# A change to a kernel

A Trainium2 kernel in raw Bass. Each change is traced through the code before it is run; then its result is given, and at the end why.

## The inputs

The reference program's inputs, by name, type and shape:

~~~text
x: float32 [8, 256, 256]
cond_2048: float32 [8, 512]
mask_BxSx1_fk1: float32 [8, 256, 1]
L0_cond_ln_g: float32 [256]
L0_cond_ln_b: float32 [256]
L0_cond_ada_w: float32 [768, 512]
L0_cond_ada_b: float32 [768]
L0_cond_in_proj_w: float32 [1024, 256]
L0_cond_conv_w: float32 [512, 4]
L0_cond_conv_b: float32 [512]
L0_cond_x_proj_w: float32 [96, 512]
L0_cond_dt_proj_w: float32 [512, 64]
L0_cond_dt_proj_b: float32 [512]
L0_cond_A_log: float32 [512, 16]
L0_cond_D_param: float32 [512]
L0_cond_out_proj_w: float32 [256, 512]
L1_cond_ln_w: float32 [256]
L1_cond_ln_b: float32 [256]
L1_cond_Wq: float32 [256, 256]
L1_cond_bq: float32 [256]
L1_cond_Wk: float32 [256, 256]
L1_cond_bk: float32 [256]
L1_cond_Wv: float32 [256, 256]
L1_cond_bv: float32 [256]
L1_cond_W_emb: float32 [512, 512]
L1_cond_b_emb: float32 [512]
L1_cond_ln2_w: float32 [256]
L1_cond_ln2_b: float32 [256]
L1_cond_W_out: float32 [256, 256]
L1_cond_b_out: float32 [256]
~~~

## The kernel

This version passes the check below. Parts that the changes do not touch are left out, as marked.

~~~python
from contextlib import ExitStack
import concourse.bass as bass
from concourse import mybir
F32 = mybir.dt.float32
BF16 = mybir.dt.bfloat16
ALU = mybir.AluOpType
ACT = mybir.ActivationFunctionType
AX = mybir.AxisListType
P = 128
NB, T, D, DI, N = 8, 256, 256, 512, 16
RANK, TAPS, HEADS = 64, 4, 8
DH = D // HEADS
KC = 512 // P
KD = D // P
DC = DI // P
TC = T // P
NQ = 4
UPC = N // NQ
U = DC * UPC
NU = NQ * T
# ... lines 21 to 23 left out
DBUF, XBUF = 10, 3
# ... lines 25 to 27 left out
ONES_ROW = RANK + 2 * N
# ... lines 29 to 31 left out
NROW = (4 * D + NB * T) // P
COLS = {}
_at = 0
for _name, _n in (("A_log", DC * N), ("conv_w", DC * TAPS), ("conv_b", DC), ("D_par", DC), ("ln_g", KD),
                  ("ln_b", KD), ("ada_b", 2 * KD), ("emb_b", 2 * KD), ("ln1_w", KD), ("ln1_b", KD), ("ln2_w", KD),
                  ("ln2_b", KD), ("mask", NB * TC),
                  ("bias_rows", 4 * D // P), ("mask_rows", NB * T // P)):
# ... lines 39 to 69 left out
def build(nc, a, out):
    ctx = ExitStack()
    with ctx:
# ... lines 73 to 78 left out
        def sem(name):
            return ctx.enter_context(nc.semaphore(name))
        par = sb("par", [P, NPAR])
        ident = sb("ident", [P, P])
# ... lines 83 to 85 left out
        wxp = sb("wxp", [P, DC, RANK + 2 * N])
        wdt = sb("wdt", [ONES_ROW + 1, DI])
        wo = sb("wo", [P, DC, D])
        wqkvo = sb("wqkvo", [P, 4, KD, D])
        ones3 = sbb("ones3", [SPLIT, T])
        rows3 = sbb("rows3", [SPLIT, 4 * D + NB * T])
# ... lines 92 to 105 left out
        xnT = sb("xnT", [P, KD, T])
        u = sb("u", [P, 2, DC, T])
        zs = sb("zs", [P, 2, TC, DI])
        xdbl = sb("xdbl", [ONES_ROW + 1, T])
        conv = sb("conv", [P, DC, T])
        wtap = sb("wtap", [P, TAPS - 1, KD, FOLD_N])
        vln = conv
        dt, dtu = sb("dt", [P, 2, DC, T]), sb("dtu", [P, 2, DC, T])
        Br, Cr = sb("Br", [P, N, T]), sb("Cr", [P, N, T])
        hs = sb("hs", [P, DBUF, NQ, T])
        yg = sb("yg", [P, DC, T])
        ygT = sb("ygT", [P, TC, DI])
        uD = sb("uD", [P, 2, T])
# ... lines 119 to 122 left out
        xT = sb("xT", [P, KD, T])
# ... lines 124 to 126 left out
        ke = sb("ke", [P, KD, T])
        vm = sb("vm", [P, TC, D])
        qT, kT = sb("qT", [P, KD, T]), sb("kT", [P, TC, D])
# ... lines 130 to 135 left out
        rows_dram = nc.dram_tensor("rows_split", (3, 4 * D + NB * T), BF16, kind="Internal").ap()
        bc_dram = nc.dram_tensor("bc_rows", (2, 2 * N, T), F32, kind="Internal").ap()
        ring = ps("ring", [P, 2, NQ, T])
        sums = ps("sums", [P, 2 * TC, P])
        YT, spare = sums[:, 0:TC, :], sums[:, TC:2 * TC, :]
        PX = ps("PX", [P, 2, T])
        PY = ps("PY", [P, 2, T])
        PZ = ps("PZ", [P, 2, T])
        wrow = hs[:, 1, 1:NQ, :]
        last_row = fin[:, 0, :]
        staged = hs[:, 5:10].rearrange("p s n t -> p (s n t)")
# ... lines 147 to 149 left out
        s_ld_ident = sem("ld_ident")
# ... lines 151 to 166 left out
        s_m0_ready = sem("m0_ready")
        s_gate8_ready = sem("gate8_ready")
        s_gate_stored = sem("gate_stored")
        s_split_step = sem("split_step")
        s_split_ready = sem("split_ready")
        s_split_stored = sem("split_stored")
        s_rows_ready = sem("rows_ready")
        s_st0_ready = sem("st0_ready")
        s_ve0_ready = sem("ve0_ready")
        s_rs0_ready = sem("rs0_ready")
        s_xhat_ready = sem("xhat_ready")
        s_xT_mm = sem("xT_mm")
        s_xn_ready = sem("xn_ready")
        s_xz_mm = sem("xz_mm")
        s_conv0_ready = sem("conv0_ready")
        s_tap_done = sem("tap_done")
        s_u_first = sem("u_first")
        s_u_ready = sem("u_ready")
        s_z_ready = sem("z_ready")
        s_xp_mm = sem("xp_mm")
        s_xdbl_ready = sem("xdbl_ready")
        s_bc_stored = sem("bc_stored")
        s_dt_mm = sem("dt_mm")
        s_vpos_ready = sem("vpos_ready")
# ... lines 191 to 196 stand in the diff
        s_first_dtu = sem("first_dtu")
        s_first_dt = sem("first_dt")
        s_vln_ready = sem("vln_ready")
        s_dt_sum = sem("dt_sum")
        s_dtu_ready = sem("dtu_ready")
        s_dt_ready = sem("dt_ready")
        s_da_ready = sem("da_ready")
        s_dbu_first = sem("dbu_first")
        s_dbu_ready = sem("dbu_ready")
        s_scan_done = sem("scan_done")
        s_hc_dve = sem("hc_dve")
        s_hc_pool = sem("hc_pool")
        s_y_acc = sem("y_acc")
        s_ygT_ready = sem("ygT_ready")
        s_uD_ready = sem("uD_ready")
        s_uD_added = sem("uD_added")
        s_yback_mm = sem("yback_mm")
        s_yg_ready = sem("yg_ready")
        s_out_mm = sem("out_mm")
        s_gated = sem("gated")
        s_x1_ready = sem("x1_ready")
        s_st1_ready = sem("st1_ready")
        s_ve1_ready = sem("ve1_ready")
        s_rs1_ready = sem("rs1_ready")
# ... lines 221 to 254 left out
        b_loaded, c_loaded = [sem(f"b_loaded{q}") for q in range(UPC)], [sem(f"c_loaded{q}") for q in range(UPC)]
# ... lines 256 to 270 left out
        def xz_bank(b, h):
            if b == 0:
                return (PX, PY, PZ, ring[:, 0, 0:2, :])[h]
            return (PX, PY, PX, PY)[h] if b == 1 else PX
        def y_bank(b):
            return ring[:, 0, 0:2, :] if b == LAST_B else PY
        def z_bank(b):
            return ring[:, 0, 2:4, :] if b == LAST_B else PZ
        def v_bank(b):
            return ring[:, 1, 0:2, :] if b == LAST_B else PY
        def k_bank(b):
            return ring[:, 1, 2:4, :] if b == LAST_B else PZ
        def last_half(c):
            return (y_bank(LAST_B), PX)[c][:, 0, :]
# ... lines 285 to 290 left out
        def over_batches(col):
            return col.unsqueeze(2).to_broadcast([P, col.shape[1], NB])
        block = ctx.enter_context(nc.Block())
        @block.sync
        def _(sp):
            def load_x(b):
                if b >= XBUF:
                    sp.wait_ge(s_x1_ready, b - XBUF + 1)
                sp.dma_start(xg[:, b % XBUF], a["x"][b].rearrange("(c p) d -> p c d", p=P)).then_inc(
                    x_loaded[b % XBUF], 16)
            def broadcast_b(b, q):
                if b >= 1:
                    sp.wait_ge(s_dbu_ready, U * b - UPC + q)
                sp.dma_start(Br[:, NQ * q:NQ * q + NQ],
                             bc_dram[b % 2, NQ * q:NQ * q + NQ].unsqueeze(0).to_broadcast([P, NQ, T])).then_inc(b_loaded[q], 16)
            def broadcast_c(b, q):
                if b >= 1:
                    last = U * b - UPC + q
                    if by_pool(last):
                        sp.wait_ge(s_hc_pool, pool_units(last + 1))
                    else:
                        sp.wait_ge(s_hc_dve, dve_units(last + 1))
                sp.dma_start(Cr[:, NQ * q:NQ * q + NQ],
                             bc_dram[b % 2, N + NQ * q:N + NQ * q + NQ].unsqueeze(0).to_broadcast([P, NQ, T])).then_inc(
                                 c_loaded[q], 16)
            def broadcast_bc(b):
                sp.wait_ge(s_xdbl_ready, b + 1)
# ... lines 318 to 327 stand in the diff
                        broadcast_b(b, q)
                    for q in range(UPC):
                        broadcast_c(b, q)
            def load_gate(b):
                if b >= 2:
                    sp.wait_ge(s_gated, b - 1)
                sp.dma_start(gate[:, b % 2, :], gate_dram[b].unsqueeze(0).to_broadcast([P, D])).then_inc(
                    gate_loaded[b % 2], 16)
            def store(b):
                sp.wait_ge(s_fin_ready, b + 1)
                sp.dma_start(out[b].rearrange("(c p) d -> p c d", p=P), fin[:, :, :]).then_inc(s_out_stored, 16)
            def load_seg(tile, src, seg, n, sem):
                sp.dma_start(tile, src[:, seg:seg + n].rearrange("(k p) e -> p k e", p=P)).then_inc(sem, 16)
            sp.dma_start(cT[:, :, :], a["cT"].rearrange("(k p) b -> p k b", p=P)).then_inc(s_ld_par, 16)
            sp.dma_start(par[:, :], a["par"]).then_inc(s_ld_par, 16)
            load_x(0)
            load_seg(adaT[:, :, 0], a["ada_wT"], 0, D, s_ld_ada[0])
            load_seg(adaT[:, :, 1], a["ada_wT"], D, D, s_ld_ada[1])
            sp.dma_start(ident[:, :], a["ident"]).then_inc(s_ld_ident, 16)
            load_seg(win[:, :, 0:DI], a["in_wT"], 0, DI, s_ld_win)
            load_seg(win[:, :, DI:2 * DI], a["in_wT"], DI, DI, s_ld_win2)
            sp.dma_start(wxp[:, :, :], a["xp_wT"].rearrange("(k p) e -> p k e", p=P)).then_inc(s_ld_w, 16)
            sp.dma_start(wdt[0:RANK, :], a["dt_wT"]).then_inc(s_ld_w, 16)
            sp.dma_start(wdt[ONES_ROW:ONES_ROW + 1, :], a["dt_b"].unsqueeze(0)).then_inc(s_ld_w, 16)
            load_x(1)
            sp.dma_start(gb8[:, :], a["ada_b"][2 * D:3 * D].unsqueeze(0).to_broadcast([NB, D])).then_inc(s_ld_emb, 16)
# ... lines 354 to 356 left out
            sp.dma_start(wrow, a["tap_rows"][1:TAPS, FOLD_LO:FOLD_LO + FOLD_N].unsqueeze(0).to_broadcast([P, TAPS - 1, FOLD_N])).then_inc(
                s_ld_taps, 16)
            sp.dma_start(last_row, a["tap_rows"][0, FOLD_LO:FOLD_LO + FOLD_N].unsqueeze(0).to_broadcast([P, FOLD_N])).then_inc(
# ... lines 360 to 367 left out
            for at, n, lo in ((0, 4 * D, 0), (4 * D, NB * T, 4 * D // P)):
# ... lines 369 to 372 left out
            for s, p in enumerate(THIRDS):
                sp.dma_start(rows3[p:p + 1, :], rows_dram[s].unsqueeze(0)).then_inc(s_rows_ready, 16)
# ... lines 375 to 394 left out
        def _(pool):
# ... lines 396 to 402 left out
            nc.gpsimd.memset(wdt[RANK:ONES_ROW, :], 0.0).then_inc(s_pool_const, 1)
            pool.wait_ge(s_pool_const, 6)
            nc.gpsimd.memset(xdbl[ONES_ROW:ONES_ROW + 1, :], 1.0).then_inc(s_pool_const, 1)
# ... lines 406 to 421 left out
            def softplus_sum(b, h):
                if (b, h) == (0, 1):
                    pool.wait_ge(s_dtu_ready, 1)
                    pool.wait_ge(s_dt_ready, 1)
                pool.wait_ge(s_vln_ready, 2 * b + h + 1)
                half = slice(2 * h, 2 * h + 2)
                nc.gpsimd.tensor_tensor(dt[:, b % 2, half], dt[:, b % 2, half], vln[:, half], ALU.add).then_inc(
                    s_dt_sum, 1)
                pool.wait_ge(s_dt_sum, 2 * b + h + 1)
                nc.gpsimd.tensor_tensor(dtu[:, b % 2, half], dt[:, b % 2, half], u[:, b % 2, half],
                                        ALU.mult).then_inc(s_dtu_ready, 1)
                pool.wait_ge(s_dtu_ready, 2 * b + h + 1)
                nc.gpsimd.memset(dt[:, b % 2, half, 0:1], BIG).then_inc(s_dt_ready, 1)
            def softplus_0(b):
                if b >= 1:
                    softplus_sum(b, 0)
            def softplus_1(b):
                softplus_sum(b, 1)
            def inputs_of(b, i):
                g, dc, q = U * b + i, i // UPC, i % UPC
                if g == 0:
                    return
                if g == 1:
                    pool.wait_ge(s_first_dtu, 1)
# ... lines 446 to 452 stand in the diff
                nc.gpsimd.tensor_tensor(
                    hs[:, g % DBUF], dtu[:, b % 2, dc, :].unsqueeze(1).to_broadcast([P, NQ, T]),
                    Br[:, NQ * q:NQ * q + NQ, :], ALU.mult).then_inc(s_dbu_ready, 1)
            def states_times_c(b, i):
                g, q = U * b + i, i % UPC
                pool.wait_ge(s_scan_done, g + 1)
                if i < 2 * UPC:
                    pool.wait_ge(c_loaded[q], 16 * (b + 1))
                nc.gpsimd.tensor_tensor(hs[:, g % DBUF], hs[:, g % DBUF], Cr[:, NQ * q:NQ * q + NQ, :],
                                        ALU.mult).then_inc(s_hc_pool, 1)
            def residual(b):
                pool.wait_ge(s_gated, b + 1)
                nc.gpsimd.tensor_tensor(x1[:, b % 2], x1[:, b % 2], xg[:, b % XBUF], ALU.add).then_inc(s_x1_ready, 1)
            def rstd1(b):
                if b >= 1:
                    pool.wait_ge(s_xh_ready, TC * b)
                rstd(s_st1_ready, b, mv1, ve1, rs1, nb1, s_ve1_ready, s_rs1_ready, s_nbp1)
            def rstd2(b):
                if b >= 1:
                    pool.wait_ge(s_yh_ready, TC * b)
                rstd(s_st2_ready, b, mv2, ve2, rs2, nb2, s_ve2_ready, s_rs2_ready, s_nbp2)
            def scale_taps():
                pool.wait_ge(s_ld_taps, 32)
                pool.wait_ge(s_ld_win, 16)
                for s in range(1, TAPS):
                    nc.gpsimd.tensor_tensor(wtap[:, s - 1], win[:, :, FOLD_LO:FOLD_LO + FOLD_N],
                                            wrow[:, s - 1, :].unsqueeze(1).to_broadcast([P, KD, FOLD_N]), ALU.mult).then_inc(s_taps_ready, 1)
                pool.wait_ge(s_taps_ready, TAPS - 1)
            def scale_last_tap():
                pool.wait_ge(s_xz_mm, 4 + 2)
                part = win[:, :, FOLD_LO:FOLD_LO + FOLD_N]
                nc.gpsimd.tensor_tensor(part, part, last_row.unsqueeze(1).to_broadcast([P, KD, FOLD_N]),
# ... lines 485 to 512 left out
        def _(act):
# ... lines 514 to 526 left out
            def modulated(b):
# ... lines 528 to 530 left out
                for k in range(KD):
                    nc.scalar.activation(xnT[:, k, :], PX[:, k, :], ACT.Identity, bias=m0b[:, k, b:b + 1],
                                         scale=m0s[:, k, b:b + 1]).then_inc(s_xn_ready, 1)
            def conv_last_tap(b, h):
# ... lines 535 to 537 left out
                for e in range(2):
                    dc = 2 * h + e
                    tap = 1.0 if folded(b, h) else pcol("conv_w", TAPS * dc + 3, TAPS * dc + 4)
                    nc.scalar.activation(conv[:, dc, :], xz_bank(b, h)[:, e, :], ACT.Identity, bias=pcol("conv_b", dc, dc + 1),
                                         scale=tap).then_inc(s_conv0_ready, 1)
            def copy_z(b):
                if b == 0:
                    return
                act.wait_ge(s_xz_mm, 4 * b + 3)
                if b >= 2:
                    act.wait_ge(s_ygT_ready, DC * (b - 1))
                nc.scalar.activation(zs[:, b % 2, 0, :], flat(xz_bank(b, 2)), ACT.Copy).then_inc(s_z_ready, 1)
            def silu_z_first(b):
                if b == 0:
                    act.wait_ge(s_xz_mm, 3)
                    nc.scalar.activation(zs[:, 0, 0, :], flat(PZ), ACT.Silu).then_inc(s_z_ready, 2)
                else:
                    act.wait_ge(s_z_ready, 3 * b + 1)
                    nc.scalar.activation(zs[:, b % 2, 0, :], zs[:, b % 2, 0, :], ACT.Silu).then_inc(s_z_ready, 1)
            def silu_z_second(b):
                act.wait_ge(s_xz_mm, 4 * b + 4)
                nc.scalar.activation(zs[:, b % 2, 1, :], flat(xz_bank(b, 3)), ACT.Silu).then_inc(s_z_ready, 1)
            def silu_u_half(h):
                act.wait_ge(s_tap_done, 6 * (h + 1))
                half = slice(2 * h, 2 * h + 2)
                nc.scalar.activation(u[:, 0, half], conv[:, half], ACT.Silu).then_inc((s_u_first, s_u_ready)[h], 1)
            def silu_u(b):
                act.wait_ge(s_conv0_ready, DC * (b + 1))
                act.wait_ge(s_tap_done, taps_until(b, 1))
                if b >= 2:
# ... lines 568 to 576 stand in the diff
                act.wait_ge(s_dt_mm, 2 * b + h + 1)
                if (b, h) == (0, 0):
                    softplus_first()
                    return
                if b >= 2:
                    act.wait_ge(s_da_ready, U * (b - 1))
                    act.wait_ge(s_dtu_ready, 2 * (b - 1))
                nc.scalar.activation(dt[:, b % 2, half], PX[:, :, :], ACT.Relu).then_inc(s_vpos_ready, 1)
                act.wait_ge(s_u_ready, b + 1)
                nc.scalar.activation(vln[:, half], PX[:, :, :], ACT.Abs).then_inc(s_vabs_ready, 1)
                if (b, h) != (0, 1):
                    softplus_log(b, h)
            def softplus_first():
                act.wait_ge(s_u_ready, 1)
                nc.scalar.activation(dt[:, 0, 0], PX[:, 0, :], ACT.Relu)
                nc.scalar.activation(vln[:, 0], PX[:, 0, :], ACT.Abs).then_inc(s_first_abs, 1)
                act.wait_ge(s_first_abs, 1)
                nc.scalar.activation(vln[:, 0], vln[:, 0], ACT.Exp, scale=-1.0).then_inc(s_first_exp, 1)
                act.wait_ge(s_first_exp, 1)
                nc.scalar.activation(vln[:, 0], vln[:, 0], ACT.Ln, bias=1.0).then_inc(s_first_vln, 1)
                nc.scalar.activation(dt[:, 0, 1], PX[:, 1, :], ACT.Relu).then_inc(s_vpos_ready, 1)
                nc.scalar.activation(vln[:, 1], PX[:, 1, :], ACT.Abs).then_inc(s_vabs_ready, 1)
            def softplus_second():
                act.wait_ge(s_vabs_ready, 1)
                nc.scalar.activation(vln[:, 1], vln[:, 1], ACT.Exp, scale=-1.0).then_inc(s_vexp_ready, 1)
                act.wait_ge(s_vexp_ready, 1)
                nc.scalar.activation(vln[:, 1], vln[:, 1], ACT.Ln, bias=1.0).then_inc(s_vln_ready, 1)
            def softplus_log(b, h):
                half = slice(2 * h, 2 * h + 2)
                act.wait_ge(s_vabs_ready, 2 * b + h + 1)
                nc.scalar.activation(vln[:, half], vln[:, half], ACT.Exp, scale=-1.0).then_inc(s_vexp_ready, 1)
                act.wait_ge(s_vexp_ready, 2 * b + h + 1)
                nc.scalar.activation(vln[:, half], vln[:, half], ACT.Ln, bias=1.0).then_inc(s_vln_ready, 1)
            def skip_term(b, dc):
                if DC * b + dc >= 2:
                    act.wait_ge(s_uD_added, DC * b + dc - 1)
                nc.scalar.activation(uD[:, dc % 2, :], u[:, b % 2, dc, :], ACT.Copy,
                                     scale=pcol("D_par", dc, dc + 1)).then_inc(s_uD_ready, 1)
            def decays(b, i):
                g, dc, q = U * b + i, i // UPC, i % UPC
                if g == 0:
                    act.wait_ge(s_first_dt, 1)
                elif g == UPC:
                    act.wait_ge(s_dt_ready, 1)
                elif i % (U // 2) == 0:
# ... lines 622 to 627 stand in the diff
                    else:
                        act.wait_ge(s_hc_dve, dve_units(g - 1))
                for j in range(NQ):
                    c = N * dc + NQ * q + j
                    ins = nc.scalar.activation(ring[:, g % 2, j, :], dt[:, b % 2, dc, :], ACT.Exp,
                                               scale=Aneg[:, c:c + 1])
                ins.then_inc(s_da_ready, 1)
            def copy_yg(b):
                for h, bank in ((0, z_bank(b)), (1, y_bank(b))):
                    act.wait_ge(s_yback_mm, 2 * b + h + 1)
                    if b >= 1:
                        act.wait_ge(s_out_mm, b)
                    nc.scalar.activation(yg[:, 2 * h:2 * h + 2, :], bank[:, :, :], ACT.Copy).then_inc(s_yg_ready, 1)
            def normalize1(b):
                act.wait_ge(s_rs1_ready, 2 * b + 2)
                if b >= 1:
                    act.wait_ge(s_yT_mm, b)
                normalize(xh, x1[:, b % 2], rs1, nb1, s_xh_ready)
            def normalize2(b):
                act.wait_ge(s_rs2_ready, 2 * b + 2)
                act.wait_ge(s_x1T_mm, b + 1)
                normalize(xh, yq, rs2, nb2, s_yh_ready)
            def norm1(b):
                act.wait_ge(s_x1T_mm, b + 1)
# ... lines 652 to 698 left out
            def last_copy_kT():
                act.wait_ge(s_kT_mm, NB)
                nc.scalar.activation(kT[:, :, :], PX[:, :, :], ACT.Copy).then_inc(s_kT_ready, 1)
            def last_steps():
                copy_qT(LAST_B - 1)
                last_yg((3,), z_bank(LAST_B))
                copy_kT(LAST_B - 1)
                last_normalize1(0)
                last_normalize1(1)
                norm1(LAST_B)
                normalize2(LAST_B - 1)
                exp_k(LAST_B)
                last_copy_kT()
                exp_q(LAST_B)
                copy_qT(LAST_B)
                nc.scalar.preload_act_table_set("silu_and_others")
                silu_h(LAST_B - 1)
                last_normalize2(0)
                last_normalize2(1)
                finish(LAST_B - 1)
                silu_h(LAST_B)
            def conv_last_tap_0(b):
                conv_last_tap(b, 0)
            def conv_last_tap_1(b):
                conv_last_tap(b, 1)
            def softplus_parts_0(b):
                softplus_parts(b, 0)
# ... lines 726 to 736 stand in the diff
                if 1 <= b < NB:
                    silu_u(b)
                if b >= 3:
                    silu_h(b - 3)
                nc.scalar.preload_act_table_set("natural_log_exp_and_others")
            setup()
            for g in range(FIRST, NB * U):
                if 0 <= g < NB * U:
                    decays(g // U, g % U)
                if g == 0:
                    softplus_parts(0, 1)
                if g == 1:
                    softplus_second()
                for dc in range(DC):
                    b = due(g, UPC * dc - 2)
                    if b is not None:
                        skip_term(b, dc)
                if g == LAST_B * U + 14:
                    last_yg((2,), PX)
                for slot, step in ((-17, normalize0), (-16, modulated), (-15, conv_last_tap_0), (-12, conv_last_tap_1),
                                   (-11, copy_z), (-6, copy_xdbl), (-5, softplus_parts_0), (-3, softplus_parts_1),
                                   (19, copy_yg), (25, normalize1), (26, norm1), (30, exp_q), (30, exp_k), (31, mask_v), (32, copy_qT),
                                   (33, copy_kT), (38, normalize2), (42, finish)):
                    late = 2 if step is conv_last_tap_0 else 1 if step is modulated else 0
# ... lines 761 to 767 left out
                if g == LAST_B * U + 13:
                    last_yg((0, 1), PX)
                if (g + 9) % U == 0 and 0 <= (g + 9) // U < NB + 3:
                    silus((g + 9) // U)
            last_steps()
        @block.vector
        def _(dve):
            V = nc.vector
            def stats(b, src, st, mv, ready):
                for c in range(TC):
                    V.bn_stats(st[:, c, :], src[:, c, :]).then_inc(ready, 1)
                for c in range(TC):
                    dve.wait_ge(ready, 2 * TC * b + TC)
                    V.bn_aggr(mv[:, c, :], st[:, c, :]).then_inc(ready, 1)
            def stats0(b):
                dve.wait_ge(x_loaded[b % XBUF], 16 * (b // XBUF + 1))
                if b >= 1:
                    dve.wait_ge(s_ve0_ready, b)
                stats(b, xg[:, b % XBUF], st0, mv0, s_st0_ready)
            def conv_taps(b, h):
                if folded(b, h):
                    return
                dve.wait_ge(s_conv0_ready, DC * b + 2 * h + 2)
                for s in range(1, TAPS):
                    for e in range(2):
                        dc = 2 * h + e
                        if s > 1:
                            dve.wait_ge(s_tap_done, taps_until(b, h) - 6 + 2 * (s - 2) + e + 1)
# ... lines 796 to 801 stand in the diff
                dve.wait_ge(s_first_sum, 1)
# ... lines 803 to 810 stand in the diff
                V.tensor_tensor(dt[:, 0, 1], dt[:, 0, 1], vln[:, 1], ALU.add).then_inc(s_dt_sum, 1)
                dve.wait_ge(s_dt_sum, 1)
                V.tensor_tensor(dtu[:, 0, 1], dt[:, 0, 1], u[:, 0, 1], ALU.mult).then_inc(s_dtu_ready, 1)
                dve.wait_ge(s_dtu_ready, 1)
                V.memset(dt[:, 0, 1, 0:1], BIG).then_inc(s_dt_ready, 1)
            def scan_unit(b, i):
                g = U * b + i
                q = i % UPC
                dve.wait_ge(s_da_ready, g + 1)
                if g == 0:
                    dve.wait_ge(s_dbu_first, 1)
                else:
                    dve.wait_ge(s_dbu_ready, g)
                driven = hs[:, g % DBUF].rearrange("p n t -> p (n t)")
                decays = ring[:, g % 2].rearrange("p n t -> p (n t)")
                V.tensor_tensor_scan(driven if by_pool(g) else decays, decays, driven, 0.0, ALU.mult, ALU.add).then_inc(
                    s_scan_done, 1)
                if by_pool(g):
                    return
                dve.wait_ge(s_scan_done, g + 1)
                if i < 2 * UPC:
                    dve.wait_ge(c_loaded[q], 16 * (b + 1))
                V.tensor_tensor(hs[:, g % DBUF], ring[:, g % 2], Cr[:, NQ * q:NQ * q + NQ, :], ALU.mult).then_inc(s_hc_dve, 1)
            def gate_y(b, dc):
                dve.wait_ge(s_y_acc, U * b + UPC * (dc + 1))
# ... lines 836 to 838 left out
                V.tensor_tensor(ygT[:, :, P * dc:P * dc + P], YT[:, :, :], zs[:, b % 2, :, P * dc:P * dc + P],
                                ALU.mult).then_inc(s_ygT_ready, 1)
            def gate_x(b):
# ... lines 842 to 845 left out
                V.tensor_tensor(x1[:, b % 2], PY[:, :, :], gate[:, b % 2, :].unsqueeze(1).to_broadcast([P, TC, D]),
# ... lines 847 to 850 left out
            def max_qk(b):
# ... lines 852 to 860 left out
                V.tensor_tensor(qe[:, :, :].rearrange("p c (h e) -> p (c h) e", h=HEADS), heads,
                                qmax[:, :, :].rearrange("p c h -> p (c h)").unsqueeze(2).to_broadcast(
# ... lines 863 to 876 left out
            def normalize_q(b):
# ... lines 878 to 880 left out
                V.tensor_tensor(yq[:, :, :].rearrange("p c (h e) -> p (c h) e", h=HEADS),
                                PY[:, :, :].rearrange("p c (h e) -> p (c h) e", h=HEADS),
                                rq[:, :, :].rearrange("p c h -> p (c h)").unsqueeze(2).to_broadcast(
# ... lines 884 to 901 left out
            def setup():
# ... lines 903 to 906 left out
                pm = PX[:, 0, 0:2 * KD * NB].rearrange("p (j b) -> p j b", b=NB)
# ... lines 908 to 951 left out
            def last_y(c):
# ... lines 953 to 958 left out
                V.tensor_tensor(yq[:, c, :].rearrange("p (h e) -> p h e", h=HEADS),
                                last_half(c).rearrange("p (h e) -> p h e", h=HEADS),
                                rq[:, c, :].unsqueeze(2).to_broadcast([P, HEADS, DH]), ALU.mult).then_inc(s_last_added, 1)
# ... lines 962 to 964 left out
                i = LAST_B % 2
                dve.wait_ge(s_o_mm, LAST_B + c + 1)
                V.tensor_tensor(x1[:, i, c], last_half(c), x1[:, i, c], ALU.add).then_inc(s_last_out, 1)
            def last_steps():
                gate_y(LAST_B, DC - 1)
                last_x1(0)
                last_x1(1)
                head_blocks(LAST_B - 1)
                normalize_q(LAST_B - 1)
                stats2(LAST_B - 1)
                max_qk(LAST_B)
                sum_k(LAST_B)
                dve.wait_ge(s_v_mm, NB)
                for c in range(TC):
                    V.tensor_scalar(vm[:, c, :], v_bank(LAST_B)[:, c, :], pcol("mask", TC * LAST_B + c, TC * LAST_B + c + 1), None,
                                    ALU.mult).then_inc(s_v_ready, 1)
                head_blocks(LAST_B)
                last_y(0)
                last_y(1)
                last_finish(0)
                last_finish(1)
            def conv_taps_0(b):
                conv_taps(b, 0)
            def conv_taps_1(b):
# ... lines 989 to 994 stand in the diff
                if g == 1:
                    second_inputs()
                for dc in range(DC):
                    b = due(g, UPC * (dc + 1))
                    if b is not None:
                        gate_y(b, dc)
                for slot, step in ((-25, stats0), (-16, conv_taps_0), (-14, conv_taps_1), (21, gate_x),
                                   (22, stats1), (27, max_qk), (30, sum_k), (32, head_blocks), (33, normalize_q),
                                   (34, stats2)):
                    b = due_by(g, slot, 3 if step in (conv_taps_0, conv_taps_1) else 0)
                    if b is not None:
                        step(b)
                if g == -21:
                    setup()
                for at, step in ((3, setup_gate8), (8, add_emb_bias)):
                    if g == at:
                        step()
            last_steps()
        @block.tensor
        def _(pe):
            M = nc.tensor.matmul
            def keep_on(n, first=False):
                for i in range(n):
                    M(spare, ones3[:, 0:P], ones3[:, :], start=first and i == 0, stop=False, skip_group_check=True)
            def transposes(dst, src):
                for k in range(2):
                    for c in range(2):
                        ins = nc.tensor.transpose(dst[:, k, P * c:P * c + P], src[:, c, P * k:P * k + P], ident[:, :])
                return ins
            def setup_mods(pm, w, lo, loads=None):
                for j in range(2 * KD):
                    if loads and j % KD == 0:
                        pe.wait_ge(loads[j // KD], 16)
                    for k in range(KC):
                        ins = M(pm[:, j, :], w[:, k, lo + j // KD, P * (j % KD):P * (j % KD) + P], cT[:, k, :],
                                start=(k == 0), stop=(k == KC - 1))
                return ins
            def setup_ada():
                pe.wait_ge(s_pool_const, 4)
                keep_on(32, True)
                pe.wait_ge(s_sc_ready, 1)
                pm = PX[:, 0, 0:2 * KD * NB].rearrange("p (j b) -> p j b", b=NB)
                setup_mods(pm, adaT, 0, s_ld_ada).then_inc(s_mod_mm, 1)
                keep_on(4)
            def setup_emb():
# ... lines 1040 to 1042 left out
                for k in range(KC):
                    ins = M(PZ[0:NB, 1, :], cT[:, k, :], adaT[:, k, 2], start=(k == 0), stop=(k == KC - 1))
# ... lines 1045 to 1047 left out
            def transpose_x(b):
                pe.wait_ge(s_xhat_ready, TC * (b + 1))
                if b == 0:
                    pe.wait_ge(s_ld_ident, 16)
# ... lines 1052 to 1054 left out
                transposes(PX, xhat).then_inc(s_xT_mm, 1)
                if b == 0:
                    keep_on(8)
# ... lines 1058 to 1061 left out
            def in_proj(b, h):
# ... lines 1063 to 1078 left out
                if h < 2:
                    for e in range(2):
                        lo = P * (2 * h + e)
                        for k in range(KD):
                            ins = M(xz_bank(b, h)[:, e, :], win[:, k, lo:lo + P], xnT[:, k, :], start=(k == 0),
                                    stop=(k == KD - 1))
                else:
                    c = h - 2
                    for k in range(KD):
                        ins = M(flat(xz_bank(b, h)), xnT[:, k, P * c:P * c + P], win[:, k, DI:2 * DI], start=(k == 0),
                                stop=(k == KD - 1))
                ins.then_inc(s_xz_mm, 1)
                if b == 0 and h == 3:
                    keep_on(12)
            def taps_of_block(b, h, e):
                if e == 0:
                    wait_x_read(b, h - 1)
                    if b == 2:
                        pe.wait_ge(s_taps_ready, TAPS)
                lo = P * (2 * h + e)
                for s in range(TAPS):
                    for k in range(KD):
                        w = wtap[:, s - 1, k, lo - FOLD_LO:lo - FOLD_LO + P] if s else win[:, k, lo:lo + P]
                        ins = M(PX[:, e, s:T], w, xnT[:, k, 0:T - s], start=(s == 0 and k == 0),
                                stop=(s == TAPS - 1 and k == KD - 1), skip_group_check=True)
                if e == 1:
                    ins.then_inc(s_xz_mm, 1)
            def x_proj(b):
                if b >= 1:
                    pe.wait_ge(s_z_ready, 3 * b + 3)
                if b == 0:
                    pe.wait_ge(s_ld_w, 48)
                    pe.wait_ge(s_pool_const, 8)
                    pe.wait_ge(s_u_first, 1)
                else:
                    pe.wait_ge(s_u_ready, b + 1)
                for k in range(DC):
                    if (b, k) == (0, DC // 2):
                        pe.wait_ge(s_u_ready, 1)
# ... lines 1118 to 1123 stand in the diff
                else:
                    pe.wait_ge(s_vabs_ready, 2 * b + 1)
                for e in range(2):
# ... lines 1127 to 1134 stand in the diff
                    pe.wait_ge(s_hc_pool, pool_units(g + 1))
                else:
                    pe.wait_ge(s_hc_dve, dve_units(g + 1))
                if q == 0:
                    pe.wait_ge(s_uD_ready, DC * b + dc + 1)
                    if DC * b + dc >= 1:
                        pe.wait_ge(s_ygT_ready, DC * b + dc)
                    for c in range(TC):
                        ins = M(YT[:, c, :], uD[:, dc % 2, P * c:P * c + P], ident[:, :], is_transpose=True,
                                start=(c == 0), stop=False, skip_group_check=True)
                    ins.then_inc(s_uD_added, 1)
                for j in range(NQ):
                    for c in range(TC):
                        ins = M(YT[:, c, :], hs[:, g % DBUF, j, P * c:P * c + P], ident[:, :], is_transpose=True,
                                start=False, stop=(q == UPC - 1 and j == NQ - 1 and c == TC - 1),
                                skip_group_check=True)
                ins.then_inc(s_y_acc, 1)
            def transpose_back(b):
                pe.wait_ge(s_ygT_ready, DC * (b + 1))
                if b == 0:
                    pe.wait_ge(s_gate8_ready, 1)
                    pe.wait_ge(s_emb_ready, 1)
                elif b < LAST_B:
                    pe.wait_ge(s_att_ready, KD * b)
                    pe.wait_ge(s_qrec_ready, b)
                    pe.wait_ge(s_yq_ready, b)
                for h, bank in ((0, z_bank(b)), (1, y_bank(b))):
                    for e in range(2):
                        for c in range(TC):
                            ins = nc.tensor.transpose(bank[:, e, P * c:P * c + P], ygT[:, c, P * (2 * h + e):P * (2 * h + e) + P], ident[:, :])
# ... lines 1165 to 1173 left out
            def last_back(dcs, bank, until):
                pe.wait_ge(s_ygT_ready, DC * LAST_B + until)
                for i, dc in enumerate(dcs):
                    for c in range(TC):
                        ins = nc.tensor.transpose(bank[:, i, P * c:P * c + P], ygT[:, c, P * dc:P * dc + P], ident[:, :])
                ins.then_inc(s_last_yback, len(dcs))
            def out_part(c, dcs):
                for k in dcs:
                    ins = M(last_half(c), yg[:, k, P * c:P * c + P], wo[:, k, :], start=(k == 0), stop=(k == DC - 1),
# ... lines 1183 to 1188 left out
            def out_half(dst, c):
                for k in range(DC):
                    ins = M(dst, yg[:, k, P * c:P * c + P], wo[:, k, :], start=(k == 0), stop=(k == DC - 1))
# ... lines 1192 to 1198 left out
            def bias_rows(dst, w):
                M(dst[:, :, :], ones3[:, 0:P], rows3[:, D * w:D * w + D].unsqueeze(1).to_broadcast([SPLIT, TC, D]), start=True,
                  stop=False, skip_group_check=True)
            def half_rows(dst, w, b, c):
                for k in range(KD):
                    ins = M(dst, xT_of(b)[:, k, P * c:P * c + P], wqkvo[:, w, k, :], start=False,
# ... lines 1205 to 1211 left out
            def q_and_k(b):
                pe.wait_ge(s_xT_ready, KD * (b + 1))
                for h in range(KD):
                    M(PZ[:, h, :], rows3[:, D + P * h:D + P * h + P], ones3[:, :], start=True, stop=False)
                    for k in range(KD):
                        M(PZ[:, h, :], wqkvo[:, 1, k, P * h:P * h + P], xT[:, k, :], start=False, stop=False)
                    ins = M(PZ[:, h, :], ones3[:, 0:P], rows3[:, 4 * D + T * b:4 * D + T * b + T], start=False, stop=True)
# ... lines 1219 to 1235 left out
            def head_sums(b):
                for c in range(TC):
                    for h in range(KD):
                        lo = HEADS * c + HEADS // KD * h
                        ins = M(v_bank(b)[:, 0, lo:lo + HEADS // KD] if b == LAST_B else PZ[:, 1, lo:lo + HEADS // KD], qT[:, h, P * c:P * c + P], blockmask[:, 0::DH], start=True,
                                stop=True)
                return ins
            def k_times_v(b):
# ... lines 1244 to 1247 left out
                for h in range(KD):
                    for c in range(TC):
                        ins = M(k_bank(b)[:, 0, P * h:P * h + P], kT[:, c, P * h:P * h + P], vm[:, c, P * h:P * h + P],
                                start=(c == 0), stop=(c == TC - 1))
                ins.then_inc(s_att_mm, 1)
            def q_times_att(b):
                pe.wait_ge(s_att_ready, KD * (b + 1))
                for c in range(TC):
                    for h in range(KD):
                        ins = M(PY[:, c, P * h:P * h + P], qT[:, h, P * c:P * c + P], att[:, h, :], start=True,
# ... lines 1258 to 1264 left out
            def output(b):
# ... lines 1266 to 1269 left out
                for c in range(TC):
                    ins = M(PY[:, c, :], ident[:, :], x1[:, b % 2, c, :], start=False, stop=True, skip_group_check=True)
                ins.then_inc(s_o_mm, 1)
            def turn_half(dst, src, c):
                for k in range(KD):
                    ins = nc.tensor.transpose(dst[:, k, P * c:P * c + P], src[:, c, P * k:P * k + P], ident[:, :])
                return ins
            def last_steps():
# ... lines 1278 to 1285 left out
                for h in range(KD):
                    M(k[:, h, :], rows3[:, D + P * h:D + P * h + P], ones3[:, :], start=True, stop=False, skip_group_check=True)
                    M(k[:, h, :], ones3[:, 0:P], rows3[:, 4 * D + T * b:4 * D + T * b + T], start=False, stop=False,
                      skip_group_check=True)
                bias_rows(v, 2)
                keep_on(3)
# ... lines 1292 to 1294 left out
                keep_on(2)
# ... lines 1296 to 1299 left out
                keep_on(4)
                for j in range(KD):
                    pe.wait_ge(s_xT_ready, KD * LAST_B + j + 1)
                    for h in range(KD):
                        ins = M(k[:, h, :], wqkvo[:, 1, j, P * h:P * h + P], xnT[:, j, :], start=False, stop=(j == KD - 1),
# ... lines 1305 to 1310 left out
                transposes(PX, ke).then_inc(s_kT_mm, 1)
# ... lines 1312 to 1321 left out
                for c in range(TC):
                    for h in range(KD):
                        ins = M(last_half(c)[:, P * h:P * h + P], qT[:, h, P * c:P * c + P], att[:, h, :], start=True, stop=True)
# ... lines 1325 to 1328 left out
                keep_on(4)
# ... lines 1330 to 1333 left out
                for c in range(TC):
                    M(last_half(c), ones3[:, 0:P], rows3[:, 3 * D:4 * D], start=True, stop=False, skip_group_check=True)
                keep_on(6)
                for j in range(KD):
                    pe.wait_ge(s_hT_ready, KD * LAST_B + j + 1)
                    for c in range(TC):
                        ins = M(last_half(c), xnT[:, j, P * c:P * c + P], wqkvo[:, 3, j, :], start=False, stop=(j == KD - 1),
# ... lines 1341 to 1362 left out
            for g in range(FIRST, NB * U):
# ... lines 1364 to 1370 left out
                if g == LAST_B * U + 12:
                    pe.wait_ge(s_last_yg, 2)
                    last_back((2,), PX, 3)
# ... lines 1374 to 1381 left out
                if g == LAST_B * U + 10:
                    pe.wait_ge(s_vabs_ready, 2 * NB)
                    last_back((0, 1), PX, 2)
# ... lines 1385 to 1389 left out
def kernel(x, cond_2048, mask_BxSx1_fk1, L0_cond_ln_g, L0_cond_ln_b, L0_cond_ada_w, L0_cond_ada_b, L0_cond_in_proj_w,
# ... lines 1391 to 1409 left out
    arrays = {
        "x": x, "cT": np.asarray(cond_2048).T, "par": par, "ident": np.eye(P, dtype=np.float32),
        "blockmask": (heads[:, None] == heads[None, :]).astype(np.float32), "ada_wT": np.asarray(L0_cond_ada_w).T,
        "ada_b": L0_cond_ada_b, "in_wT": np.asarray(L0_cond_in_proj_w).T, "xp_wT": np.asarray(L0_cond_x_proj_w).T,
        "tap_rows": np.asarray(L0_cond_conv_w).reshape(DI, TAPS).T[::-1],
        "dt_wT": np.asarray(L0_cond_dt_proj_w).T, "dt_b": L0_cond_dt_proj_b, "out_wT": np.asarray(L0_cond_out_proj_w).T, "Wq": L1_cond_Wq,
# ... lines 1416 to 1421 left out
    out = nc.dram_tensor("out", (NB, T, D), F32, kind="ExternalOutput").ap()
# ... lines 1423 to 1425 left out
~~~

## The check

Each version is built for the chip and then run in the instruction-level simulator with its race detector on. The run must end, and the outputs must be finite and agree with the reference within bounds. A version can fail by a data race, a semaphore race, a deadlock, NaN or inf, wrong values, a read of memory that it has not written, or a refusal by the build. The simulator fills memory that was never written with NaN and refuses most reads of bytes that still belong to an earlier tile. The race detector takes semaphore waits and drains, with what follows from them, as order. Queue order serves between TensorE's matmuls and transposes, except in the row-tile case below; on another engine it does not order a compute instruction's write after an earlier compute instruction's read, whatever the distance. It also counts as data races, when nothing orders them, two engines on one PSUM bank and 32-partition quadrant, reads included; two matmuls from different row tiles of one tiling mode into one bank and quadrant; and two Pool instructions in which different Q7 cores both read or both write the same 16 partitions, the cores being counted from each operand's start partition. A wait on an engine's compute instruction covers its earlier compute instructions. Most reads of SBUF or PSUM bytes last written under another tensor's name are refused, padding included.

## Change 1, to the kernel above

~~~diff
--- before.py
+++ after.py
@@ -191,6 +191,7 @@
         s_vabs_ready = sem("vabs_ready")
         s_vexp_ready = sem("vexp_ready")
         s_first_abs = sem("first_abs")
+        s_first_b = sem("first_b")
         s_first_exp = sem("first_exp")
         s_first_vln = sem("first_vln")
         s_first_sum = sem("first_sum")
@@ -318,10 +319,10 @@
                 sp.dma_start(bc_dram[b % 2], xdbl[RANK:RANK + 2 * N, :]).then_inc(s_bc_stored, 16)
                 sp.wait_ge(s_bc_stored, 16 * (b + 1))
                 if b == 0:
-                    broadcast_b(b, 0)
                     for q in range(1, UPC):
                         broadcast_b(b, q)
                         broadcast_c(b, q - 1)
+                    broadcast_b(b, 0)
                     broadcast_c(b, UPC - 1)
                 else:
                     for q in range(UPC):
@@ -446,7 +447,7 @@
                     pool.wait_ge(s_first_dt, 1)
                 if g == 5:
                     pool.wait_ge(s_emb_mm, 2)
-                if dc == 0:
+                if dc == 0 or g == UPC:
                     pool.wait_ge(b_loaded[q], 16 * (b + 1))
                 if g >= DBUF:
                     pool.wait_ge(s_y_acc, sums_until(g - DBUF))
@@ -568,9 +569,10 @@
                     act.wait_ge(s_uD_ready, DC * (b - 1))
                 nc.scalar.activation(u[:, b % 2], conv[:, :, :], ACT.Silu).then_inc(s_u_ready, 1)
             def copy_xdbl(b):
+                if b == 0:
+                    return
                 act.wait_ge(s_xp_mm, b + 1)
-                if b >= 1:
-                    act.wait_ge(s_bc_stored, 16 * b)
+                act.wait_ge(s_bc_stored, 16 * b)
                 nc.scalar.activation(xdbl[0:ONES_ROW, :], PX[0:ONES_ROW, 0, :], ACT.Copy).then_inc(s_xdbl_ready, 1)
             def softplus_parts(b, h):
                 half = slice(2 * h, 2 * h + 2)
@@ -622,6 +624,8 @@
                     act.wait_ge(s_dt_ready, 2 * b + i // (U // 2) + 1)
                 if g == 0:
                     act.wait_ge(s_aneg_ready, 1)
+                if g == 1:
+                    act.wait_ge(s_dbu_first, 1)
                 if g >= 2:
                     if by_pool(g - 2):
                         act.wait_ge(s_scan_done, g - 1)
@@ -726,11 +730,11 @@
             def softplus_parts_1(b):
                 softplus_parts(b, 1)
             def silus(b):
+                if b == 0:
+                    nc.scalar.preload_act_table_set("silu_and_others")
+                    silu_u_half(0)
                 if b < NB:
                     silu_z_first(b)
-                if b == 0:
-                    silu_u_half(0)
-                if b < NB:
                     silu_z_second(b)
                 if b == 0:
                     silu_u_half(1)
@@ -796,6 +800,9 @@
                         w = pcol("conv_w", TAPS * dc + 3 - s, TAPS * dc + 4 - s)
                         V.scalar_tensor_tensor(conv[:, dc, s:], xz_bank(b, h)[:, e, 0:T - s], w, conv[:, dc, s:], ALU.mult,
                                                ALU.add).then_inc(s_tap_done, 1)
+            def first_xdbl():
+                dve.wait_ge(s_xp_mm, 1)
+                V.tensor_copy(xdbl[0:ONES_ROW, :], PX[0:ONES_ROW, 0, :]).then_inc(s_xdbl_ready, 1)
             def first_inputs():
                 dve.wait_ge(s_first_vln, 1)
                 V.tensor_tensor(dt[:, 0, 0], dt[:, 0, 0], vln[:, 0], ALU.add).then_inc(s_first_sum, 1)
@@ -803,8 +810,8 @@
                 V.tensor_tensor(dtu[:, 0, 0], dt[:, 0, 0], u[:, 0, 0], ALU.mult).then_inc(s_first_dtu, 1)
                 dve.wait_ge(s_first_dtu, 1)
                 V.memset(dt[:, 0, 0, 0:1], BIG).then_inc(s_first_dt, 1)
-                dve.wait_ge(b_loaded[0], 16)
-                V.tensor_tensor(hs[:, 0], dtu[:, 0, 0, :].unsqueeze(1).to_broadcast([P, NQ, T]), Br[:, 0:NQ, :],
+                dve.wait_ge(s_first_b, 1)
+                V.tensor_tensor(hs[:, 0], dtu[:, 0, 0, :].unsqueeze(1).to_broadcast([P, NQ, T]), ring[:, 1],
                                 ALU.mult).then_inc(s_dbu_first, 1)
             def second_inputs():
                 dve.wait_ge(s_vln_ready, 1)
@@ -989,6 +996,7 @@
                 conv_taps(b, 1)
             for g in range(FIRST, NB * U):
                 if g == 0:
+                    first_xdbl()
                     first_inputs()
                 if 0 <= g < NB * U:
                     scan_unit(g // U, g % U)
@@ -1118,6 +1126,12 @@
                     ins = M(PX[0:RANK + 2 * N, 0, :], wxp[:, k, :], u[:, b % 2, k, :], start=(k == 0),
                             stop=(k == DC - 1))
                 ins.then_inc(s_xp_mm, 1)
+            def first_b():
+                pe.wait_ge(s_ld_ident, 16)
+                for n in range(NQ):
+                    row = ident[0:ONES_ROW + 1, RANK + n:RANK + n + 1]
+                    ins = M(ring[:, 1, n, :], row.to_broadcast([ONES_ROW + 1, P]), xdbl[:, :], start=True, stop=True)
+                ins.then_inc(s_first_b, 1)
             def dt_proj(b, h):
                 if h == 0:
                     pe.wait_ge(s_xdbl_ready, b + 1)
@@ -1127,8 +1141,10 @@
                     lo = P * (2 * h + e)
                     ins = M(PX[:, e, :], wdt[:, lo:lo + P], xdbl[:, :], start=True, stop=True)
                 ins.then_inc(s_dt_mm, 1)
+                if (b, h) == (0, 0):
+                    first_b()
                 if b == 0:
-                    keep_on(8)
+                    keep_on(4)
             def sum_states(b, i):
                 g, dc, q = U * b + i, i // UPC, i % UPC
                 if by_pool(g):
~~~

### Trace

1. The hunks, in order.
- New semaphore `s_first_b`.
- `broadcast_bc`, b == 0: `broadcast_b(b, 0)` moves behind the q loop; touches `Br[:, 0:4]`, `b_loaded[0]`.
- Pool `inputs_of`: the wait on `b_loaded[q]` also runs at `g == UPC`, that is g = 4.
- ACT `copy_xdbl`: returns for b == 0; the waits on `s_xp_mm` and `s_bc_stored` stay for b >= 1.
- ACT `decays`: g == 1 waits `s_dbu_first >= 1` before it writes `ring[:, 1]`.
- ACT `silus(0)`: a table preload, then `silu_u_half(0)` ahead of `silu_z_first(0)`.
- DVE `first_xdbl`: copies `PX[0:96, 0, :]` to `xdbl[0:96]`, increments `s_xdbl_ready`.
- DVE `first_inputs`: waits `s_first_b`, reads `ring[:, 1]` in place of `Br[:, 0:NQ]`.
- DVE loop: `first_xdbl()` at g == 0, before `first_inputs()`.
- PE `first_b`: four matmuls into `ring[:, 1, n, :]` from `ident` and `xdbl`.
- PE `dt_proj`: calls `first_b()` after (0, 0); `keep_on(8)` becomes `keep_on(4)`.

2. `s_xdbl_ready` counts. Batch 0 now gets its one increment from DVE, batches 1 to 7 from ACT, so the value after batch b stays b + 1. Can ACT's increment for b = 1 meet a wait for 1? `copy_xdbl(1)` waits `s_bc_stored >= 16`, that store follows `sp.wait_ge(s_xdbl_ready, 1)`, which only the DVE copy can meet. The same chain orders ACT's write of `xdbl` for batch 1 after the DVE write and the store's read. For b = 7 the waits are `s_xp_mm >= 8` and `s_bc_stored >= 112`, unchanged.

3. PX around `first_xdbl`. The read waits `s_xp_mm >= 1`, the last `x_proj(0)` matmul. The next write, `dt_proj(0, 0)`, waits `s_xdbl_ready >= 1`. Could ACT touch bank `PX[:, 0]` meanwhile? Its earlier read, `conv_last_tap(0, 0)`, precedes `silu_u_half(0)` on ACT, and `x_proj` waits `s_u_first`. Its later read, `softplus_first`, follows `act.wait_ge(s_dt_mm, 1)`. The removed b == 0 block took `s_xp_mm >= 1` off ACT; `s_dt_mm >= 1` implies it. The copy is fp32 from PSUM, 96 partitions from partition 0, with one PSUM input, which VectorE may take.

4. Deadlock on the new DVE position. `first_xdbl` at g == 0 needs `x_proj(0)`, which needs `s_u_first` and `s_u_ready >= 1`, hence `s_tap_done` 6 and 12, from `conv_taps(0, h)` at slots -16 and -14, earlier on DVE. Ahead of these, at g = -21, DVE has `setup`; between these and g = 0 it has `stats0(1)` at g = -9 (if `due_by` maps it so); the printed waits of `stats0` are `x_loaded` and `s_ve0_ready`, and neither names `xdbl`. `conv_taps(1, h)` falls at g >= 0, after the copy. ACT lost a wait at slot -6 and so blocks less. At g = 1 ACT waits `s_dbu_first`: DVE needs `s_first_vln` (slot -5, already issued on ACT) and `s_first_b`. PE issues `first_b` directly after `dt_proj(0, 0)` with only `s_ld_ident >= 16` in front. `softplus_parts(0, 1)` at g = 0 is issued on ACT before `decays` of g = 1, so `dt_proj(0, 1)` keeps its `s_vabs_ready >= 1`. No cycle forms.

5. Values of `first_b`. `ONES_ROW` = 64 + 32 = 96, so K = 97. `lhsT` is `ident[0:97, 64 + n]` repeated over 128 columns: `lhsT[k, p]` is 1 for k = 64 + n. The output `[p, t]` is `xdbl[64 + n, t]` on all partitions. `bc_dram[0, n]` holds `xdbl[RANK + n]`, so `Br[:, n]` held the same rows for n = 0 to 3. Rows 0 to 95 come from the DVE copy, row 96 from the Pool memset of 1.0, which `x_proj(0)` covers with `s_pool_const >= 8`; no NaN meets a zero. PE already waited `s_xdbl_ready >= 1` in `dt_proj`. A stationary operand with free step 0 is new; the Trainium skill does not say whether it is refused, so this stays open as a build risk.

6. Banks of `ring[:, 1]`. `ring` is 2 × 4 × 256 fp32 = 8 KiB per partition; `ring[:, 1]` is its banks 2 and 3, two n per bank, 256 columns per matmul. Each matmul has `start=True`. The Trainium skill, page "PSUM — Partial Sum Buffer", states that such a matmul clears the written-bits of the bank but not the data, so n = 1 leaves the values of n = 0 intact. Earlier users of these banks: `xz_bank(0, 3)` is `ring[:, 0, 0:2]`, bank 0, a different bank; `v_bank` and `k_bank` use `ring[:, 1]` for `LAST_B` only. DVE reads after `s_first_b >= 1`, carried by the last matmul, and TensorE queue order covers the other three, all at row 0.

7. Reuse of `ring[:, 1]`. `decays` for g = 1 overwrites it after `s_dbu_first >= 1`, the increment of the DVE read, which itself follows the PE writes. `scan_unit` g = 1 reads after `s_da_ready >= 2`. From g = 3 the old waits apply. `decays` g = 0 writes `ring[:, 0]`, banks 0 and 1, while PE and DVE use banks 2 and 3, so no bank is shared.

8. `Br[:, 0:4]` for batch 0. The wait on `b_loaded[0]` left DVE. The next reader is Pool at g = 4 (dc = 1, q = 0), which now waits `b_loaded[0] >= 16`. g = 8 and 12 come later on the same queue, behind that wait. g = 1 to 3 wait their own `b_loaded[q]`. For b = 1, g = 16 has dc = 0 and waits 32; `broadcast_b(1, 0)` waits `s_dbu_ready >= 12`, which follows g = 4 and thus the first load's completion. The reordered DMAs have no waits for b == 0, and each has its own semaphore.

9. The `silus(0)` swap. `s_u_first` now fires before ACT has read PZ in `silu_z_first(0)`. The printed `x_proj` and `dt_proj` do not write PZ, and `s_u_ready >= 1`, waited in `x_proj(0)` at k = 2, still follows both z instructions, so later PE writes to PZ remain covered. Does `silu_u_half(0)` block something it needs? It waits `s_tap_done >= 6`, which rests on `s_conv0_ready >= 2`, issued at an earlier slot. The waits of `in_proj` are left out. `silu_z_second(0)` still precedes `decays` g = 0 on `ring[:, 0, 0:2]`, at the same place as before, with `s_first_dt` following from later ACT increments.

10. `keep_on(4)` writes `spare` only, with no increment and `start=False`; the count changes no printed wait. `first_b` clears bits in ring banks, not in the bank of `sums`.

11. Weighing. Steps 2 to 10 found every new access ordered, the counts consistent and the values equal to the old broadcast. The riskiest new access is ACT's overwrite of `ring[:, 1]` at g = 1 against the DVE read, closed by `act.wait_ge(s_dbu_first, 1)`; next is Pool's read of `Br[:, 0:4]`, closed by `g == UPC`. The open point is the step-0 stationary operand, which no printed line shows to be refused. The version is forecast to pass.

Verdict before the run: it passes the check (chance of passing: 76 in 100).

### Result

The version passed the check.

## Why change 1 passed

A near version failed with a data race:

~~~text
RaceCondition: Single-core race (core 0)
READ(Br) without proper synchronization with prior op WRITE(Br) that updates b_loaded0 to 16, but this READ only waited on b_loaded0 >= 0. The prior op is SDMA packets on HWDGE queue of SP (qSPDynamicHW) engines 0,1,2,3,4,5,6,7,8,9,10,11,12,13,14,15 (#25 on engine 0).
Prior Instruction I-79 :  SP DMACopy out=[dt.float32@Br_set:[[4096, 128], [1, 1024]]] in=[dt.float32@bc_rows_set:[[0, 128], [1, 1024]]] queue=qSPDynamicHW mode=Copy oob_is_err=True cce_op=AluOpType.bypass single_packet=False ant_dge_precooked=True  update:S[b_loaded0]+=16
[cut]
~~~

From that version to this one:

~~~diff
--- before.py
+++ after.py
@@ -448,5 +448,5 @@
                 if g == 5:
                     pool.wait_ge(s_emb_mm, 2)
-                if dc == 0:
+                if dc == 0 or g == UPC:
                     pool.wait_ge(b_loaded[q], 16 * (b + 1))
                 if g >= DBUF:
~~~

The exposed place is `Br[:, 0:NQ]` in batch 0. In the passing kernel the only wait on its load's own semaphore was `dve.wait_ge(b_loaded[0], 16)` in `first_inputs`. Pool's `inputs_of` returns at g == 0, before its own wait, so its reads of `Br[:, 0:4]` at g = 4, 8 and 12 were covered through that DVE wait. Pool's `s_y_acc` wait starts at g = 10 and can have covered g = 12 alone. For g = 4 and 8 the link was an earlier Pool wait on a later DVE increment, likely `s_dtu_ready >= 1` in `softplus_sum(0, 1)`; Pool's loop is left out, so the link is not printed.

The change removes the DVE wait and issues `broadcast_b(b, 0)` later. Pool at g = 4 (dc = 1, q = 0) reads `Br[:, 0:4]`, and `if dc == 0 or g == UPC:` makes it wait `b_loaded[0] >= 16`; g = 8 and 12 follow on that queue.

Without `or g == UPC` the near version failed: READ(Br) "only waited on b_loaded0 >= 0" against I-79, the DMA updating `b_loaded0` to 16. The reader is cut from the message; it is likely g = 4. The rule comes from the message and from the Trainium skill, "DMA: Bandwidth & Descriptors": only a DMA's full count of 16 shows its data landed. The DMAs of `b_loaded[1..3]` are issued before this load here, so waits on them do not cover it. A chip run: not run.

The trace in hindsight. The forecast was right. Step 8 decided it: it followed the removed `b_loaded[0]` wait to Pool at g = 4 and closed it with `g == UPC`. One sentence of step 4 is false: the `s_vabs_ready >= 1` that `dt_proj(0, 1)` waits for comes from `softplus_first` in `softplus_parts(0, 0)`, not from `softplus_parts(0, 1)`, which itself waits `s_dt_mm >= 2` from `dt_proj(0, 1)`. Its conclusion, that no cycle forms, still holds. Step 11 ranked this place second, behind `ring[:, 1]`; the near run shows the `Br` race, while the version without `act.wait_ge(s_dbu_first, 1)` is not run. The doubt of step 5, the stationary operand with step 0, is settled for the build and the simulator, not for the chip. Step 4 rested on a guess about `due_by` and on left-out waits of `setup`; step 3 on the order of ACT's slots, part of which is left out; step 9 on those of `in_proj`.

To carry over. When a change removes the first reader of a DMA-loaded buffer together with its wait, or moves that DMA later, list every remaining reader and find for each a wait or drain from which that DMA's completion follows, as it does from a wait on its own semaphore at the full count. Check loop guards such as `dc == 0` that sit behind an early return for the first trip.
